# A change to a kernel

A Trainium2 kernel in raw Bass. Each change is traced through the code before it is run; then its result is given, and at the end why.

## The inputs

The reference program's inputs, by name, type and shape:

~~~text
L0_attn_hidden_states: float32 [1, 2048, 256]
L0_attn_w_qkv: float32 [768, 256]
L0_attn_w_o: float32 [256, 256]
L0_ffn_Wg: float32 [16, 256]
L0_ffn_balance_bias: float32 [16]
L0_ffn_W1: float32 [16, 256, 128]
L0_ffn_W2: float32 [16, 128, 256]
L1_attn_W: float32 [256, 768]
L1_attn_b: float32 [768]
L1_ffn_w_router: float32 [256, 16]
L1_ffn_we1: float32 [16, 256, 128]
L1_ffn_we3: float32 [16, 256, 128]
L1_ffn_we2: float32 [16, 128, 256]
L1_ffn_ws1: float32 [256, 512]
L1_ffn_ws3: float32 [256, 512]
L1_ffn_ws2: float32 [512, 256]
~~~

## The kernel

This version passes the check below. Parts that the changes do not touch are left out, as marked.

~~~python
from contextlib import ExitStack
import concourse.bass as bass
from concourse import mybir
ALU = mybir.AluOpType
ACT = mybir.ActivationFunctionType
F32 = mybir.dt.float32
BF16 = mybir.dt.bfloat16
I32 = mybir.dt.int32
U32 = mybir.dt.uint32
AX_X = mybir.AxisListType.X
P = 128
S = 2048
D = 256
T = S // P
KH = D // P
CH = 512
C = S // CH
TC = CH // P
# ... lines 19 to 22 left out
E = 16
HID = 128
HS = 512
TOP0, TOP1 = 2, 4
# ... lines 27 to 32 stand in the diff
PARTS = 3
Q_PART = [0, 0, 0, 1, 1, 2]
# ... lines 35 to 39 left out
class Steps:
    def __init__(self, eng, sem):
        self.eng, self.sem, self.n = eng, sem, 0
    def __call__(self, instruction):
        instruction.then_inc(self.sem, 1)
        self.n += 1
    def sync(self):
        self.eng.wait_ge(self.sem, self.n)
    def then(self, instruction):
        self(instruction)
        self.sync()
class Memory:
    def __init__(self, nc, ctx):
        self.nc, self.ctx = nc, ctx
    def sb(self, name, shape, dt=F32):
        return self.ctx.enter_context(self.nc.sbuf_tensor(name, shape, dt))
    def ps(self, name, shape, dt=F32):
        return self.ctx.enter_context(self.nc.psum_tensor(name, shape, dt))
    def sem(self, name):
        return self.ctx.enter_context(self.nc.semaphore(name))
    def scratch(self, name, shape, dt=F32):
        return self.nc.dram_tensor(name, shape, dt, kind="Internal").ap()
# ... lines 62 to 74 left out
def norm_stats(dve, step, x, stat, c, std_wanted):
    tiles = range(c * TC, (c + 1) * TC)
# ... lines 77 to 82 left out
    dve.tensor_scalar(stat["var"][:, c * TC:(c + 1) * TC], stat["mv"][:, c * TC:(c + 1) * TC, 1], EPS, None,
                      ALU.add).then_inc(std_wanted, 1)
# ... lines 85 to 89 left out
def route(dve, step, r, scores, top, tiles, eps, factor, masks_ready, ranks_ready, ranks, slots_ready, ranks_read=None):
# ... lines 91 to 125 left out
    count, before, total, rank = r["count"], r["before"], r["total"], r["ps_rank"]
# ... lines 127 to 155 left out
    step.then(dve.tensor_tensor(count[:, :, :], rank.rearrange("p (i e) -> p e i", e=E),
                                before[:, :, :], ALU.add))
    yield
    for k in range(top):
        step.then(dve.tensor_tensor(r["any"][:, :, :], r["hot"][:, k, :, :],
# ... lines 161 to 167 stand in the diff
    yield
    step.then(dve.tensor_reduce(r["tilef"][:, 0:tiles], r["ended"][:, 0:tiles, :], AX_X, ALU.add))
    yield
    step.then(dve.tensor_scalar(r["tilef"][:, 0:tiles], r["tilef"][:, 0:tiles], float(E - 1), None, ALU.min))
    yield
    dve.tensor_copy(r["tile_e"][:, EPAD:EPAD + tiles], r["tilef"][:, 0:tiles]).then_inc(slots_ready, 1)
# ... lines 174 to 178 left out
PB = 4
def load_keys(eng, m, g, tokens, done):
    for t in range(TERMS):
        src = m.qk_parts[K_PART[t], D + g * HG * HD:D + (g + 1) * HG * HD, tokens]
        eng.dma_start(m.ks[g % 2][t * HD:(t + 1) * HD, :, tokens], src.rearrange("(h d) t -> d h t", d=HD)).then_inc(done, 16)
def load_queries(eng, m, g, c, done):
# ... lines 185 to 203 stand in the diff
    m.ident16 = m.sb("ident16", [P, P], BF16)
    m.ones_f = m.sb("ones_f", [P, P])
# ... lines 206 to 216 left out
    m.r = {
# ... lines 218 to 221 left out
        "total_i": m.sb("total_i", [P, E], I32), "end": m.sb("end", [P, E]),
        "slotf": m.sb("slotf", [P, TOP1, T]), "slot": m.sb("slot", [P, TOP1, T], U32),
        "ended": masks[0:1, :, :, :].rearrange("p k i e -> p (k i e)")[:, 0:NT1 * E].rearrange("p (t e) -> p t e", e=E),
        "tilef": m.sb("tilef", [1, NT1]), "tile_e": m.sb("tile_e", [1, EPAD + NT1 + 3 * EPAD], I32),
        "iota_e": m.iota_f[:, 0:E].unsqueeze(1), "iota_t": m.iota_f, "ones_e": m.ones_f[:, 0:E],
# ... lines 227 to 235 stand in the diff
FIRST_ROWS = 10
LOAD_AHEAD = 4
ROW_COST, TURN_COST, EXP_COST = 0.1, 1.0, 0.2
def attention_plan():
# ... lines 240 to 254 left out
    for n, pair in enumerate(pairs):
# ... lines 256 to 274 left out
    plan, done, debt = [], 0, 0.0
# ... lines 276 to 298 left out
    for slot in range(NT0 + 3):
# ... lines 300 to 316 left out
def stage_first(nc, m, a):
# ... lines 318 to 324 left out
    with ExitStack() as ctx:
        l = Memory(nc, ctx)
        qs, ks = m.qs, m.ks
        NPB = 6
# ... lines 329 to 333 left out
        XB = 4
        xs = l.sb("moe0_xs", [P, XB, D])
# ... lines 336 to 340 left out
        ys = l.sb("moe0_ys", [P, XB, D])
        yg = l.sb("moe0_yg", [P, 2, TOP0, D])
        ps_st = [l.ps(f"ps_st{b}", [P, 2, CH]) for b in range(2)]
        NSM = 3
        ps_row = [l.ps(f"ps_row{b}", [P, CH]) for b in range(NSM)]
        ps_o = l.ps("ps_o", [P, CH])
# ... lines 347 to 351 left out
        xt = m.xt
        xn, stat = m.xn, m.stat
        split = probs[:, NPB // 2:NPB, :, :].rearrange("p b h t -> p (b h t)").bitcast(BF16).rearrange(
            "p (b r t) -> p b r t", b=PB, r=PARTS)
        ps_t = [ps_row[b][:, 0:D].rearrange("p (k t) -> p k t", k=KH) for b in range(2)]
# ... lines 357 to 362 left out
        x_first = [l.sem(f"a_x_in{c}") for c in range(C)]
# ... lines 364 to 371 left out
        masks_ready, slots_ready = l.sem("a_masks_ready"), l.sem("a_slots_ready")
        consts, consts16, zero_ready = l.sem("a_consts"), l.sem("a_consts16"), l.sem("a_zero_ready")
        k_in = [l.sem(f"b_k_in{b}") for b in range(2)]
        q_in = [l.sem(f"b_q_in{c}") for c in range(C)]
# ... lines 376 to 380 left out
        step_sem, pool_sem = l.sem("b_dve"), l.sem("b_pool")
        dispatched = l.sem("b_dispatched")
        x_in = [l.sem(f"moe0_x_in{b}") for b in range(XB)]
        y_out = [l.sem(f"moe0_y_out{b}") for b in range(XB)]
        h_used, hid_ready = l.sem("moe0_h_used"), l.sem("moe0_hid_ready")
        masked = l.sem("b_masked")
        gathered = [l.sem(f"moe0_gathered{b}") for b in range(2)]
        summed = l.sem("moe0_summed")
# ... lines 389 to 396 left out
        def _(sp):
# ... lines 398 to 402 left out
            for c in range(C):
                sp.dma_start(m.x[:, c * TC:(c + 1) * TC, :],
                             a["x"][0, c * CH:(c + 1) * CH, :].rearrange("(i p) d -> p i d", p=P)).then_inc(x_first[c], 16)
            sp.wait_ge(consts16, 1)
            sp.dma_start(ks[0][KROWS:MROWS, :, :].rearrange("r h (j t) -> r (h j) t", t=P),
                         m.ones16[0:PARTS, :].unsqueeze(1).to_broadcast([PARTS, HG * T, P])).then_inc(ones_in[0], 16)
            for n in range(4 * C):
# ... lines 410 to 416 stand in the diff
                    rows_out(0, 0)
            load_first_group(sp, m, C - 1)
            sp.wait_ge(qk_done, 4 * C)
            sp.dma_start(ks[1][KROWS:MROWS, :, :].rearrange("r h (j t) -> r (h j) t", t=P),
                         m.ones16[0:PARTS, :].unsqueeze(1).to_broadcast([PARTS, HG * T, P])).then_inc(ones_in[1], 16)
# ... lines 422 to 445 left out
        def _(pool):
            step = Steps(pool, pool_sem)
# ... lines 448 to 452 left out
            step(pool.affine_select(out=m.ident[:, :], in_=m.ident[:, :], compare_op=ALU.not_equal, fill=1.0,
                                    base=0, pattern=[[-1, P]], channel_multiplier=1))
            step(pool.iota(m.iota_i[:, 0:P], [[1, P]], base=0, channel_multiplier=0))
            pool.wait_ge(zero_ready, 1)
            step(pool.affine_select(out=m.before_f[:, :], in_=m.ones_f[:, :], compare_op=ALU.is_gt, fill=0.0,
                                    base=0, pattern=[[1, P]], channel_multiplier=-1))
            step(pool.affine_select(out=m.within[:, :].rearrange("p (e i) -> p e i", i=T),
                                    in_=m.ones_f[:, 0:1].unsqueeze(2).to_broadcast([P, E, T]),
                                    compare_op=ALU.is_gt, fill=0.0, base=0, pattern=[[0, E], [1, T]],
                                    channel_multiplier=0))
# ... lines 463 to 481 left out
            for u in plan:
                if u[0] == "exp":
# ... lines 484 to 498 left out
                    if k >= TC * c:
# ... lines 500 to 502 left out
                        pool.affine_select(out=corner, in_=corner, compare_op=ALU.is_ge, fill=keep, base=0,
                                           pattern=[[0, 2], [1, P]], channel_multiplier=-1).then_inc(masked, 1)
# ... lines 505 to 507 left out
                elif u[0] == "h":
# ... lines 509 to 513 left out
                    pool.tensor_tensor(hid[:, j % 2, :], h_tanh[:, j % 2, :], h_copy[:, j % 2, :],
                                       ALU.mult).then_inc(hid_ready, 1)
                elif u[0] == "y":
                    j = u[1]
                    pool.wait_ge(row_used, used(row_of["y", j]))
                    pool.dma_start(m.yd0[j * P:(j + 1) * P, :], ys[:, j % XB, :]).then_inc(y_out[j % XB], 16)
                elif u[0] == "fetch":
                    i = u[1]
                    if i == 0:
                        for b in range(XB):
                            pool.wait_ge(y_out[b], 16 * len(range(b, NT0, XB)))
                    if i >= 2:
                        pool.wait_ge(summed, (i - 1) * TOP0)
                    for k in range(TOP0):
                        pool.indirect_dma_start(out=yg[:, i % 2, k, :], out_offset=None, in_=m.yd0,
                                                in_offset=bass.IndirectOffsetOnAxis(m.r["slot"][:, k, i:i + 1], 0)
                                                ).then_inc(gathered[i % 2], 16)
        @block.scalar
        def _(act):
            def copy_output(at):
                g, c = exps[at][1:3]
                act.wait_ge(pv_done, (at + 1) // 2)
                act.copy(m.o_t[:, g, c * CH:(c + 1) * CH], ps_o[:, :]).then_inc(o_copied, 1)
# ... lines 537 to 540 left out
            act.dma_start(bias, a["balance_bias"].unsqueeze(0).to_broadcast([P, E])).then_inc(b_in, 16)
# ... lines 542 to 545 left out
            def turned_tokens(c):
                for i in range(c * TC, (c + 1) * TC):
                    act.wait_ge(t_done, i + 1)
                    act.copy(xt[:, :, i * P:(i + 1) * P], ps_t[i % 2]).then_inc(xt_ready, 1)
            def values_and_gate(c):
                for i in range(c * TC, (c + 1) * TC):
                    act.wait_ge(v_done, i + 1)
                    act.copy(m.v_all[:, i, :, 0:HD], ps_v[i % 2][:, 0:D].rearrange("p (h d) -> p h d", d=HD))
                    act.copy(scores[:, i, :], ps_v[i % 2][:, D:D + E]).then_inc(v_copied, 1)
# ... lines 555 to 561 stand in the diff
            root(0)
            turned_tokens(0)
# ... lines 564 to 586 left out
            for u in plan:
                if u[0] == "exp":
                    g, c, k = u[1:4]
# ... lines 590 to 596 stand in the diff
                    act.activation(probs[:, at % NPB, :, off:CH], ps_st[at % 2][:, :, off:CH], ACT.Exp,
                                   scale=HD ** -0.5).then_inc(exp_done, 1)
# ... lines 599 to 601 left out
                elif u[0] == "h":
                    j = u[1]
                    act.wait_ge(row_done, row_of["h", j] + 1)
                    if j >= 2:
                        act.wait_ge(hid_ready, j - 1)
                    bank = ps_row[row_of["h", j] % NSM]
                    act.activation(h_tanh[:, j % 2, :], bank[:, 0:HID], ACT.Tanh, scale=0.5)
                    act.copy(h_copy[:, j % 2, :], bank[:, 0:HID]).then_inc(h_used, 1)
            copy_output(len(exps) - 1)
        @block.vector
        def _(dve):
            step = Steps(dve, step_sem)
            turned, reduced, n = 0, 0, -1
            def rest_of(n):
# ... lines 616 to 618 left out
                dve.tensor_tensor(rest[:, n % 2, :], ps_qk[n % 2], split[:, n % PB, 0, :],
                                  ALU.subtract).then_inc(rest_ready, 1)
# ... lines 621 to 628 left out
            def before_plan():
# ... lines 630 to 648 left out
                dve.tensor_tensor(scores[:, :, :], scores[:, :, :], bias.unsqueeze(1).to_broadcast([P, T, E]),
                                  ALU.add).then_inc(logit_ready, 1)
# ... lines 651 to 671 left out
            for u in plan:
# ... lines 673 to 693 left out
                bank = ps_row[n % NSM]
# ... lines 695 to 733 left out
        def _(pe):
# ... lines 735 to 821 left out
            for u in plan:
# ... lines 823 to 828 left out
                if u[0] == "exp":
                    g, c, k, pair = u[1:]
# ... lines 831 to 853 left out
                bank = ps_row[n % NSM]
                if u[0] == "max":
# ... lines 856 to 858 left out
                    for at, (h, i, j, w) in enumerate(pieces):
                        cols = bank[:, at * w:(at + 1) * w]
# ... lines 861 to 873 left out
                elif u[0] == "x":
# ... lines 875 to 883 left out
                    pe.wait_ge(x_in[j % XB], 16 * (j // XB + 1))
# ... lines 885 to 893 left out
                elif u[0] == "g":
                    j = u[1]
                    bank_free(n)
                    pe.wait_ge(hid_ready, j + 1)
# ... lines 898 to 908 left out
def rolled(eng, lag, tiles, unroll, tick, ahead=lambda j: None):
    start = -(-(lag + 2) // unroll) * unroll
    stop = start + (tiles - start) // unroll * unroll
    for j in range(start):
        if j % unroll == 0:
            ahead(j)
        tick(j, j % unroll)
    with eng.Fori(start, stop, unroll) as j:
        ahead(j)
        for u in range(unroll):
            tick(j + u, u)
    for j in range(stop, tiles + lag):
        if j % unroll == 0:
            ahead(j)
        tick(j, j % unroll)
# ... lines 924 to 937 stand in the diff
        hid_t = l.sb("moe1_hid_t", [P, 2, P])
        ys = l.sb("moe1_ys", [P, U, D])
        yg = l.sb("moe1_yg", [P, YG, top, D])
        ps_x = [l.ps(f"moe1_ps_x{b}", [P, KH, P]) for b in range(2)]
        ps_h = [l.ps(f"moe1_ps_h{b}", [P, W1]) for b in range(2)]
        ps_g = [l.ps(f"moe1_ps_g{b}", [P, P]) for b in range(2)]
# ... lines 944 to 957 stand in the diff
        def since(j, n):
            return not isinstance(j, int) or j >= n
        @block.sync
        def _(sp):
            def tick(j, u):
# ... lines 963 to 974 stand in the diff
                             m.x[:, i:i + OUT, :]).then_inc(stored, 16)
            sp.wait_ge(stored, 16 * T // OUT)
        @block.scalar
        def _(act):
            def tick(j, u):
                if there(j):
# ... lines 981 to 984 left out
                    act.copy(xs_t[:, b, :, :], ps_x[b][:, :, :]).then_inc(x_copied, 1)
                j = j - 1
                if there(j):
                    b = (u - 1) % 2
                    act.wait_ge(h_done, j + 1)
                    if since(j, 2):
# ... lines 991 to 1001 stand in the diff
                    dve.wait_ge(act_done, j)
                    if since(j - 1, 2):
                        dve.wait_ge(g_turned, j - 2)
                    dve.tensor_tensor(hid[:, b, :], ps_h[b][:, HID:2 * HID], act_out[:, b, :],
                                      ALU.mult).then_inc(hid_ready, 1)
                if there(j - 2):
# ... lines 1008 to 1011 left out
                    dve.tensor_copy(hid_t[:, b, :], ps_g[b][:, :]).then_inc(g_copied, 1)
                if there(j - 3):
                    b = (u - 3) % 2
                    dve.wait_ge(y_done, j - 2)
                    to = (u - 3) % U
                    if since(j - 3, U):
                        dve.wait_ge(y_out[to], (j - 3 - to) * (16 // U))
# ... lines 1019 to 1044 stand in the diff
            experts = []
            def load_experts(j):
                experts[:] = nc.values_load_multi_w_load_instructions(
                    m.r["tile_e"][0:1, bass.ds(j + (EPAD - U), U + BODY)], engines=[mybir.EngineType.PE], min_val=0,
                    max_val=E - 1, skip_runtime_bounds_check_because=IN_RANGE)[1]
            def tick(j, u):
                if there(j):
                    b = u % 2
                    pe.wait_ge(x_in[u % U], (j - u % U) * (16 // U) + 16)
# ... lines 1054 to 1058 left out
                if there(j - 1):
# ... lines 1060 to 1062 left out
                    if since(j - 1, 2):
                        pe.wait_ge(hid_ready, j - 2)
# ... lines 1065 to 1068 left out
                if there(j - 2):
                    b = u % 2
                    pe.wait_ge(hid_ready, j - 1)
                    if since(j - 2, 2):
                        pe.wait_ge(g_copied, j - 3)
                    pe.transpose(ps_g[b][:, :], hid[:, b, :], m.ident[:, :]).then_inc(g_turned, 1)
                if there(j - 3):
                    b = (u - 3) % 2
                    e = experts[U + u - 3]
                    pe.wait_ge(g_copied, j - 2)
                    if since(j - 3, 2):
                        pe.wait_ge(y_copied, j - 4)
# ... lines 1081 to 1105 stand in the diff
        ws3 = l.sb("ws3", [P, KH, HS])
        bias = l.sb("bias_qkv", [P, 3 * D])
        scores = l.sb("scores2", [P, T, E])
        peak = l.sb("peak", [P, T])
        gram = l.sb("gram", [P, KH, DP])
# ... lines 1111 to 1115 left out
        t1, t2 = l.sb("t1", [P, 2 * D]), l.sb("t2", [P, D])
        bq = m.bq
# ... lines 1118 to 1125 stand in the diff
        rec = l.sb("rec", [P, 2, NH])
# ... lines 1127 to 1145 stand in the diff
        square_ready, root_ready = l.sem("e_square_ready"), l.sem("e_root_ready")
        a_done, gate_ready, b_done, hid_ready = l.sem("e_a_done"), l.sem("e_gate_ready"), l.sem("e_b_done"), l.sem("e_hid_ready")
        ab = [ps_ab, ps_t]
        r["ps_rank"], r["ps_count"] = ps_o[:, 0, :], ps_o[:, 1, :]
        block = ctx.enter_context(nc.Block())
        units = [(c, s) for c in range(C) for s in range(HS // P)]
        @block.sync
        def _(sp):
# ... lines 1154 to 1156 left out
            sp.dma_start(bias[:, :], a["b_attn"].unsqueeze(0).to_broadcast([P, 3 * D])).then_inc(b_in, 16)
            sp.dma_start(ws1[:, :, :], a["ws1"].rearrange("(k p) o -> p k o", p=P)).then_inc(s_in, 16)
            sp.dma_start(ws3[:, :, :], a["ws3"].rearrange("(k p) o -> p k o", p=P)).then_inc(s_in, 16)
            sp.dma_start(m.ws2[:, :, :], a["ws2"].rearrange("(k p) o -> p k o", p=P)).then_inc(m.tail_in, 16)
            sp.dma_start(m.w13[:, :, :, :], a["we13"].rearrange("(k p) (e h) -> p k e h", p=P, e=E)).then_inc(m.moe1_w_in, 16)
# ... lines 1162 to 1175 stand in the diff
                act.wait_ge(std_wanted, c + 1)
                act.activation(stat["std"][:, c * TC:(c + 1) * TC], stat["var"][:, c * TC:(c + 1) * TC],
                               ACT.Sqrt).then_inc(std_ready, 1)
            def copy_turned(c, tiles):
                for i in tiles:
                    i += c * TC
                    act.wait_ge(t_done, i + 1)
                    act.copy(xt[:, :, i * P:(i + 1) * P],
                             ps_t[i % 2][:, 0:D].rearrange("p (k t) -> p k t", k=KH)).then_inc(xt_ready, 1)
            for i in range(T + 1):
                if i < T:
# ... lines 1187 to 1189 left out
                    act.copy(heads_t[:, i % 2, :, :], ps_back[i % 2]).then_inc(back_copied, 1)
# ... lines 1191 to 1197 left out
            copy_turned(C - 1, range(TC))
            act.wait_ge(logit_ready, 1)
# ... lines 1200 to 1206 stand in the diff
                    act.activation(root[:, :], square[:, :], ACT.Sqrt).then_inc(root_ready, 1)
                act.wait_ge(a_done, n + 1)
                if n >= 2:
                    act.wait_ge(hid_ready, n - 1)
                act.activation(gate[:, n % 2, :], ab[n % 2][0][:, :], ACT.Silu).then_inc(gate_ready, 1)
        @block.vector
        def _(dve):
            step = Steps(dve, step_sem)
            def normalize(i):
# ... lines 1216 to 1222 left out
                dve.tensor_tensor(heads[:, i % 2, :, :], by_head[:, :, 0:HD],
                                  rec[:, i % 2, :].unsqueeze(2).to_broadcast([P, NH, HD]),
                                  ALU.mult).then_inc(heads_ready, 1)
            for i in range(T + 2):
                if i < T:
                    normalize(i)
                if i >= 2:
                    dve.wait_ge(w_done, i - 1)
                    dve.tensor_tensor(m.x[:, i - 2, :], ps_w, m.x[:, i - 2, :], ALU.add).then_inc(added, 1)
# ... lines 1232 to 1234 left out
                    if (i - 1) % TC == 0:
                        cs = slice(i - 1 - TC, i - 1)
                        dve.tensor_scalar(stat["var"][:, cs], stat["mv"][:, cs, 1], EPS, None,
                                          ALU.add).then_inc(std_wanted, 1)
# ... lines 1239 to 1253 left out
            step.then(dve.tensor_reduce(peak[:, :], ps_l[:, :, :], AX_X, ALU.max))
            dve.tensor_tensor(scores[:, :, :], ps_l[:, :, :], peak[:, :].unsqueeze(2).to_broadcast([P, T, E]),
                              ALU.subtract).then_inc(logit_ready, 1)
            dve.wait_ge(exp_ready, 1)
            step.then(dve.tensor_reduce(peak[:, :], scores[:, :, :], AX_X, ALU.add))
# ... lines 1259 to 1264 stand in the diff
            def gated(n):
                c, s = units[n]
                dve.wait_ge(gate_ready, n + 1)
                dve.wait_ge(b_done, n + 1)
                dve.tensor_tensor(hid[:, s, c * CH:(c + 1) * CH], ab[n % 2][1][:, :], gate[:, n % 2, :],
                                  ALU.mult).then_inc(hid_ready, 1)
            for n in range(BEFORE_NORMS):
                gated(n)
            dve.wait_ge(gram_copied, KH)
            for k in range(KH):
                dve.tensor_copy(sums[:, k, :], gram[:, k, D:DP].to_broadcast([P, P])).then_inc(gram_copied, 1)
# ... lines 1276 to 1287 left out
            dve.tensor_tensor(square[:, :], ps_ab[0][:, :], t1[:, :], ALU.add).then_inc(square_ready, 1)
# ... lines 1289 to 1292 left out
            dve.tensor_tensor(kv[:, :], ps_o[:, 0, :], kv[:, :], ALU.add).then_inc(norms_read, 1)
# ... lines 1294 to 1302 left out
            step.then(dve.tensor_tensor(t2[:, :], t2[:, :], t1[:, 0:D], ALU.mult))
            step.then(dve.tensor_tensor(kv[:, :], kv[:, :], t2[:, :], ALU.mult))
            step(dve.tensor_tensor(bq[:, :], bias[:, 0:D], kv[:, :], ALU.mult))
            step.then(dve.tensor_scalar(t2[:, :], kv[:, :], float(TOP1 + 1), None, ALU.mult))
            step(dve.tensor_tensor(wq[:, :, :], w[:, :, 0:D], t2[:, :].unsqueeze(1).to_broadcast([P, KH, D]), ALU.mult))
# ... lines 1308 to 1313 stand in the diff
                pe.wait_ge(xn_ready, c + 1)
                for i in range(c * TC, (c + 1) * TC):
# ... lines 1316 to 1357 left out
                            pe.wait_ge(ones_ready, 1)
                        turn_and_score(j // TC - 1)
# ... lines 1360 to 1366 stand in the diff
            mm.then_inc(gram_done, 1)
            pe.wait_ge(s_in, 32)
            def shared(n):
                c, s = units[n]
# ... lines 1371 to 1376 left out
                if n >= 2:
                    pe.wait_ge(hid_ready, n - 1)
# ... lines 1379 to 1384 left out
            pe.wait_ge(hid_ready, BEFORE_NORMS)
            pe.wait_ge(gram_copied, 2 * KH)
# ... lines 1387 to 1393 left out
            pe.wait_ge(slots_ready, 1)
# ... lines 1395 to 1403 left out
            shared(BEFORE_NORMS)
            pe.wait_ge(norms_read, 1)
# ... lines 1406 to 1416 stand in the diff
            m.xn = m.o_t[:, NG // 2:NG, :].rearrange("p g (i d) -> p (g i) d", d=D)
            m.v_all = l.sb("v_all", [P, T, NH, HD + 1])
            m.qs = [l.sb(f"qs{c}", [MROWS, HG, CH], BF16) for c in range(C)]
            m.ks = [l.sb("ks0", [MROWS, HG, S], BF16)]
            m.xt = l.sb("xt_ks1", [P, KH, S])
            m.ks.append(m.xt[0:MROWS, :, :].rearrange("p k s -> p (k s)").bitcast(BF16).rearrange(
# ... lines 1423 to 1431 stand in the diff
        m.xt2 = m.sb("xt2", [P, KH, S])
        m.hid_s = m.o_t
        m.bq = m.sb("bq", [P, D])
        m.w13 = m.sb("w13", [P, KH, E, 2 * HID])
# ... lines 1436 to 1441 stand in the diff
def kernel(L0_attn_hidden_states, L0_attn_w_qkv, L0_attn_w_o, L0_ffn_Wg, L0_ffn_balance_bias, L0_ffn_W1, L0_ffn_W2,
           L1_attn_W, L1_attn_b, L1_ffn_w_router, L1_ffn_we1, L1_ffn_we3, L1_ffn_we2, L1_ffn_ws1, L1_ffn_ws3,
# ... lines 1444 to 1464 left out
~~~

## The check

Each version is built for the chip and then run in the instruction-level simulator with its race detector on. The run must end, and the outputs must be finite and agree with the reference within bounds. A version can fail by a data race, a semaphore race, a deadlock, NaN or inf, wrong values, a read of memory that it has not written, or a refusal by the build. The simulator fills memory that was never written with NaN and refuses most reads of bytes that still belong to an earlier tile.

## Change 1, to the kernel above

~~~diff
--- before.py
+++ after.py
@@ -27,6 +27,9 @@
 NT0 = S * TOP0 // P + E - 1
 NT1 = S * TOP1 // P + E - 1
 EPAD = 8
+XW = D + 2
+YRING = 4
+YG = 8
 IN_RANGE = "the routing counts from zero and takes the minimum with E - 1"
 EPS = 1e-5
 NEG = -1e30
@@ -161,7 +164,14 @@
                                     count[:, :, :].rearrange("p e i -> p i e"), ALU.mult))
         yield
         step.then(dve.tensor_reduce(r["slotf"][:, k, :], r["any"][:, :, :], AX_X, ALU.add))
-        dve.tensor_copy(r["slot"][:, k, :], r["slotf"][:, k, :]).then_inc(slots_ready, 1)
+        if "home" not in r:
+            dve.tensor_copy(r["slot"][:, k, :], r["slotf"][:, k, :]).then_inc(slots_ready, 1)
+        else:
+            step.then(dve.tensor_copy(r["slot"][:, k, :], r["slotf"][:, k, :]))
+            step.then(dve.tensor_scalar(r["place"][:, k, :], r["slot"][:, k, :].bitcast(I32), YRING * P - 1, None,
+                                        ALU.bitwise_and))
+            dve.tensor_tensor(r["place"][:, k, :], r["home"][:, k, :], r["place"][:, k, :],
+                              ALU.subtract).then_inc(slots_ready, 1)
         yield
     step.then(dve.tensor_tensor(r["ended"][:, 0:tiles, :], r["end"][0:1, :].unsqueeze(1).to_broadcast([1, tiles, E]),
                                 r["iota_t"][0:1, 0:tiles].unsqueeze(2).to_broadcast([1, tiles, E]), ALU.is_le))
@@ -185,19 +195,22 @@
     for t in range(TERMS):
         src = m.qk_parts[Q_PART[t], g * HG * HD:(g + 1) * HG * HD, c * CH:(c + 1) * CH]
         eng.dma_start(m.qs[c][t * HD:(t + 1) * HD, :, :], src.rearrange("(h d) t -> d h t", d=HD)).then_inc(done, 16)
+def parts_written(eng, m, n):
+    eng.wait_ge(m.parts_out[n % len(m.parts_out)], 16 * (n // len(m.parts_out) + 1))
 def load_first_group(eng, m, c):
     for n in range(4 * c, 4 * c + 4):
-        eng.wait_ge(m.parts_out[n], 16)
+        parts_written(eng, m, n)
     load_keys(eng, m, 0, slice(c * CH, (c + 1) * CH), m.first_in[c])
     load_queries(eng, m, 0, c, m.first_in[c])
 CLEAR = 16
 HEAD = 11
 TURNED = 16
 def clear(eng, m, buf, first, last, done):
+    width = buf.shape[1]
     for at in range(first, last, CLEAR):
         n = min(CLEAR, last - at)
         eng.dma_start(buf.rearrange("(j p) d -> p j d", p=P)[:, at:at + n, :],
-                      m.zeros[:, :].unsqueeze(1).to_broadcast([P, n, D])).then_inc(done, 16)
+                      m.zeros[:, 0:width].unsqueeze(1).to_broadcast([P, n, width])).then_inc(done, 16)
 def common(nc, m):
     m.x = m.sb("x_res", [P, T, D])
     m.ident = m.sb("ident", [P, P])
@@ -227,9 +240,9 @@
         "within": m.within, "before16": m.before16, "ones16": m.ones16,
     }
     m.xd0 = m.scratch("xd0", [NT0 * P, D])
-    m.xd1 = m.scratch("xd1", [NT1 * P, D])
+    m.xd1 = m.scratch("xd1", [NT1 * P, XW])
     m.yd0 = m.scratch("yd0", [NT0 * P, D])
-    m.yd1 = m.scratch("yd1", [NT1 * P, D])
+    m.yd1 = m.scratch("yd1", [YRING * P + S * TOP1, D])
     m.qk_parts = m.scratch("qk_parts", [PARTS, 2 * D, S], BF16)
 TURN_AHEAD = 5
 RANKS_AT = 18
@@ -410,7 +423,7 @@
                 c, o = n // 4, n % 4
                 sp.wait_ge(low_ready, n + 1)
                 sp.dma_start(m.qk_parts[:, o * P:(o + 1) * P, c * CH:(c + 1) * CH].rearrange("r p t -> p r t"),
-                             split[:, n % PB, :, :]).then_inc(m.parts_out[n], 16)
+                             split[:, n % PB, :, :]).then_inc(m.parts_out[n % len(m.parts_out)], 16)
                 if c > 0 and o == 1:
                     load_first_group(sp, m, c - 1)
                 if n == 4 * C - 3:
@@ -555,7 +568,7 @@
             def high_and_mid(n):
                 act.wait_ge(qk_done, n + 1)
                 if n >= PB:
-                    act.wait_ge(m.parts_out[n - PB], 16)
+                    parts_written(act, m, n - PB)
                 act.copy(split[:, n % PB, 0, :], ps_qk[n % 2]).then_inc(high_ready, 1)
                 act.wait_ge(rest_ready, n + 1)
                 act.copy(split[:, n % PB, 1, :], rest[:, n % 2, :]).then_inc(mid_ready, 1)
@@ -590,7 +603,7 @@
                     off = max(0, k - TC * c) * P
                     if at == NPB // 2:
                         for n in range(4 * C - PB, 4 * C):
-                            act.wait_ge(m.parts_out[n], 16)
+                            parts_written(act, m, n)
                     act.wait_ge(st_done, at + 1)
                     if at >= NPB:
                         act.wait_ge(pv_done, (at - NPB) // 2 + 1)
@@ -924,14 +937,15 @@
 def stage_experts(nc, m, out):
     tiles, top, xd, yd = NT1, TOP1, m.xd1, m.yd1
     W1 = 2 * HID
-    YG = 4
     OUT = 2
-    U = 4
+    U = YRING
     BODY = 16
     with ExitStack() as ctx:
         l = Memory(nc, ctx)
         w1, w2 = m.w13, m.we2
-        xs = l.sb("moe1_xs", [P, U, D])
+        xs = l.sb("moe1_xs", [P, U, XW])
+        ring = l.sb("moe1_ring", [P, U], I32)
+        home = l.sb("moe1_home", [P, tiles], I32)
         xs_t = l.sb("moe1_xs_t", [P, 2, KH, P])
         act_out = l.sb("moe1_act", [P, 2, HID])
         hid = l.sb("moe1_hid", [P, 2, HID])
@@ -944,14 +958,14 @@
         ps_y = [l.ps(f"moe1_ps_y{b}", [P, D]) for b in range(2)]
         x_in = [l.sem(f"moe1_x_in{b}") for b in range(U)]
         y_out = [l.sem(f"moe1_y_out{b}") for b in range(U)]
-        gathered = [l.sem(f"moe1_gathered{b}") for b in range(YG)]
+        fetched, stored = m.fetched, m.stored
+        pool_sem, home_ready = l.sem("moe1_pool"), l.sem("moe1_home_ready")
         x_turned, x_copied = l.sem("moe1_x_turned"), l.sem("moe1_x_copied")
         h_done, act_done, hid_ready = l.sem("moe1_h_done"), l.sem("moe1_act_done"), l.sem("moe1_hid_ready")
         g_turned, g_copied = l.sem("moe1_g_turned"), l.sem("moe1_g_copied")
         y_done, y_copied = l.sem("moe1_y_done"), l.sem("moe1_y_copied")
         summed = l.sem("moe1_summed")
-        tail_done, tail_added, bias_added = l.sem("tail_done"), l.sem("tail_added"), l.sem("bias_added")
-        stored = l.sem("stored")
+        tail_done, tail_added = l.sem("tail_done"), l.sem("tail_added")
         block = ctx.enter_context(nc.Block())
         def there(j):
             return not isinstance(j, int) or 0 <= j < tiles
@@ -963,12 +977,9 @@
                 if there(j):
                     if since(j, U):
                         sp.wait_ge(x_turned, j - (U - 1))
+                        sp.wait_ge(home_ready, j - (U - 1))
                     sp.dma_start(xs[:, u % U, :], xd[bass.ds(j * P, P), :]).then_inc(x_in[u % U], 16)
-                k = j - 2 * U
-                if there(k):
-                    sp.wait_ge(y_copied, k + 1)
-                    sp.dma_start(yd[bass.ds(k * P, P), :], ys[:, u % U, :]).then_inc(y_out[u % U], 16)
-            rolled(sp, 2 * U, tiles, BODY, tick)
+            rolled(sp, 0, tiles, BODY, tick)
             for i in range(0, T, OUT):
                 sp.wait_ge(summed, (i + OUT) * top)
                 sp.dma_start(out[0, i * P:(i + OUT) * P, :].rearrange("(i p) d -> p i d", p=P),
@@ -991,11 +1002,16 @@
                         act.wait_ge(hid_ready, j - 1)
                     act.activation(act_out[:, b, :], ps_h[b][:, 0:HID], ACT.Silu).then_inc(act_done, 1)
             rolled(act, 1, tiles, BODY, tick)
+            for b in range(U):
+                act.wait_ge(y_out[b], 16 * len(range(b, tiles, U)))
+            for i in range(T):
+                if i >= YG:
+                    act.wait_ge(summed, (i - YG + 1) * top)
+                act.dma_start(yg[:, i % YG, :, :],
+                              yd[(U + i * top) * P:(U + (i + 1) * top) * P, :].rearrange("(k p) d -> p k d", p=P)
+                              ).then_inc(fetched[i % YG], 16)
         @block.vector
         def _(dve):
-            dve.tensor_tensor(m.x[:, :, :], m.x[:, :, :], m.bq[:, :].unsqueeze(1).to_broadcast([P, T, D]),
-                              ALU.add).then_inc(bias_added, 1)
-            dve.wait_ge(bias_added, 1)
             def tick(j, u):
                 if there(j - 1):
                     b = (u - 1) % 2
@@ -1019,26 +1035,32 @@
                     dve.tensor_copy(ys[:, to, :], ps_y[b][:, :]).then_inc(y_copied, 1)
             rolled(dve, 3, tiles, BODY, tick)
             for i in range(T):
-                dve.wait_ge(tail_done, i + 1)
-                dve.scalar_tensor_tensor(m.x[:, i, :], ps_h[i % 2][:, 0:D], 1.0 / (TOP1 + 1), m.x[:, i, :],
-                                         ALU.mult, ALU.add).then_inc(tail_added, 1)
-                dve.wait_ge(tail_added, i + 1)
-                dve.wait_ge(gathered[i % YG], 16 * top * (i // YG + 1))
+                t = i - TAIL_FIRST
+                if t >= 0:
+                    dve.wait_ge(tail_done, t + 1)
+                    dve.scalar_tensor_tensor(m.x[:, i, :], ps_h[t % 2][:, 0:D], 1.0 / (TOP1 + 1), m.x[:, i, :],
+                                             ALU.mult, ALU.add).then_inc(tail_added, 1)
+                    dve.wait_ge(tail_added, t + 1)
+                dve.wait_ge(fetched[i % YG], 16 * (i // YG + 1))
                 for k in range(top):
                     dve.scalar_tensor_tensor(m.x[:, i, :], yg[:, i % YG, k, :], m.r["weight"][:, i, k:k + 1],
                                              m.x[:, i, :], ALU.mult, ALU.add).then_inc(summed, 1)
                     dve.wait_ge(summed, i * top + k + 1)
         @block.gpsimd
         def _(pool):
-            for b in range(U):
-                pool.wait_ge(y_out[b], 16 * len(range(b, tiles, U)))
-            for i in range(T):
-                if i >= YG:
-                    pool.wait_ge(summed, (i - YG + 1) * top)
-                for k in range(top):
-                    pool.indirect_dma_start(out=yg[:, i % YG, k, :], out_offset=None, in_=yd,
-                                            in_offset=bass.IndirectOffsetOnAxis(m.r["slot"][:, k, i:i + 1], 0)
-                                            ).then_inc(gathered[i % YG], 16)
+            step = Steps(pool, pool_sem)
+            step.then(pool.iota(ring[:, :], [[P, U]], base=0, channel_multiplier=1))
+            for j in range(tiles + 3):
+                if j < tiles:
+                    pool.wait_ge(x_in[j % U], 16 * (j // U + 1))
+                    pool.tensor_tensor(home[:, j:j + 1], xs[:, j % U, D + 1:XW].bitcast(I32), ring[:, j % U:j % U + 1],
+                                       ALU.add).then_inc(home_ready, 1)
+                k = j - 3
+                if k >= 0:
+                    pool.wait_ge(home_ready, k + 1)
+                    pool.wait_ge(y_copied, k + 1)
+                    pool.indirect_dma_start(out=yd, out_offset=bass.IndirectOffsetOnAxis(home[:, k:k + 1].bitcast(U32), 0),
+                                            in_=ys[:, k % U, :], in_offset=None).then_inc(y_out[k % U], 16)
         @block.tensor
         def _(pe):
             pe.wait_ge(m.moe1_w_in, 32)
@@ -1081,25 +1103,28 @@
                     pe.matmul(ps_y[b][:, :], hid_t[:, b, :], w2[:, bass.ds(e, 1), :],
                               start=True, stop=True).then_inc(y_done, 1)
             rolled(pe, 3, tiles, BODY, tick, load_experts)
-            pe.wait_ge(m.tail_in, 16)
             pe.wait_ge(hid_ready, tiles)
-            for i in range(T):
-                if i >= 2:
-                    pe.wait_ge(tail_added, i - 1)
+            for i in range(TAIL_FIRST, T):
+                t = i - TAIL_FIRST
+                if t >= 2:
+                    pe.wait_ge(tail_added, t - 1)
                 for s in range(HS // P):
-                    pe.matmul(ps_h[i % 2][:, 0:D], m.hid_s[:, s, i * P:(i + 1) * P], m.ws2[:, s, :],
+                    pe.matmul(ps_h[t % 2][:, 0:D], m.hid_s[:, s, i * P:(i + 1) * P], m.ws2[:, s, :],
                               start=(s == 0), stop=False)
                 for k in range(KH):
-                    mm = pe.matmul(ps_h[i % 2][:, 0:D], m.xt2[:, k, i * P:(i + 1) * P], m.wq[:, k, :],
+                    mm = pe.matmul(ps_h[t % 2][:, 0:D], m.xt2[:, k, i * P:(i + 1) * P], m.wq[:, k, :],
                                    start=False, stop=(k == KH - 1))
                 mm.then_inc(tail_done, 1)
+TAIL_FIRST = 10
 BEFORE_NORMS = 13
 GRAM_FIRST = 8
 def stage_second(nc, m, a):
     with ExitStack() as ctx:
         l = Memory(nc, ctx)
         DP = D + 1
-        xn = l.sb("xn2", [P, T, DP])
+        xn = l.sb("xn2", [P, T, XW])
+        home = l.sb("home", [P, TOP1, T], I32)
+        place = l.sb("place", [P, TOP1, T], I32)
         w = l.sb("w_attn", [P, KH, 3 * D])
         wr = l.sb("w_router", [P, KH, E])
         ws1 = l.sb("ws1", [P, KH, HS])
@@ -1118,8 +1143,10 @@
         gate = l.sb("gate", [P, 2, CH])
         xt, hid, wq = m.xt2, m.hid_s, m.wq
         ps_t = [l.ps(f"ps_t2{b}", [P, CH]) for b in range(2)]
-        ps_g = [l.ps(f"ps_gram{b}", [P, DP]) for b in range(KH)]
-        ps_l = l.ps("ps_l2", [P, T, E])
+        banks_g = [l.ps(f"ps_gram{b}", [P, CH]) for b in range(KH)]
+        ps_g = [b[:, 0:DP] for b in banks_g]
+        bank_l = l.ps("ps_l2", [P, CH])
+        ps_l = bank_l[:, 0:T * E].rearrange("p (i e) -> p i e", e=E)
         ps_ab = [l.ps(f"ps_ab{b}", [P, CH]) for b in range(2)]
         ps_o = l.ps("ps_o2", [P, 2, D])
         wo = l.sb("wo", [P, KH, D])
@@ -1127,19 +1154,23 @@
         heads = l.sb("heads", [P, 2, NH, HD])
         heads_t = l.sb("heads_t", [P, 2, KH, P])
         ps_turn = [b[:, :].rearrange("p (g t) -> p g t", g=NG) for b in ps_ab]
-        ps_back = [b[:, 0:D].rearrange("p (k t) -> p k t", k=KH) for b in ps_g]
+        ps_back = [b[:, 0:D].rearrange("p (k t) -> p k t", k=KH) for b in banks_g]
+        ps_tail = [*banks_g, bank_l, ps_o[:, :, :].rearrange("p i d -> p (i d)"), *ps_t, *ps_ab][0:TAIL_FIRST // 2]
         ps_w = ps_o[:, 0, :]
         wo_in, turned, rec_ready = l.sem("c_wo_in"), l.sem("c_turned"), l.sem("c_rec_ready")
         heads_ready, back, back_copied = l.sem("c_heads_ready"), l.sem("c_back"), l.sem("c_back_copied")
         w_done, added = l.sem("c_w_done"), l.sem("c_added")
         stat, r = m.stat, dict(m.r)
+        r["home"], r["place"] = home, place
+        home_ready, pool_sem = l.sem("e_home_ready"), l.sem("e_pool")
+        tail_done, tail_added = l.sem("e_tail_done"), l.sem("e_tail_added")
         w_in, b_in, s_in = l.sem("e_w_in"), l.sem("e_b_in"), l.sem("e_s_in")
         std_wanted, std_ready, step_sem = l.sem("e_std_wanted"), l.sem("e_std_ready"), l.sem("e_dve")
         ones_ready = l.sem("e_ones_ready")
         xn_ready, t_done, xt_ready, l_done = l.sem("e_xn_ready"), l.sem("e_t_done"), l.sem("e_xt_ready"), l.sem("e_l_done")
         logit_ready, exp_ready = l.sem("e_logit_ready"), l.sem("e_exp_ready")
         masks_ready, ranks_ready, slots_ready = l.sem("e_masks_ready"), l.sem("e_ranks_ready"), l.sem("e_slots_ready")
-        dispatched = l.sem("e_dispatched")
+        dispatched = m.dispatched
         gram_done, gram_copied = l.sem("e_gram_done"), l.sem("e_gram_copied")
         gw_done, prod_ready, norms_done = l.sem("e_gw_done"), l.sem("e_prod_ready"), l.sem("e_norms_done")
         norms_read = l.sem("e_norms_read")
@@ -1162,14 +1193,23 @@
             sp.dma_start(m.we2[:, :, :], a["we2"].rearrange("e p d -> p e d")).then_inc(m.moe1_w_in, 16)
         @block.gpsimd
         def _(pool):
+            step = Steps(pool, pool_sem)
             pool.memset(xn[:, :, D:DP], 1.0).then_inc(ones_ready, 1)
+            pool.iota(home[:, :, :], [[P, TOP1], [TOP1 * P, T]], base=YRING * P, channel_multiplier=1).then_inc(home_ready, 1)
             pool.wait_ge(m.cleared[1], 16 * -(-NT1 // CLEAR))
             for k in range(TOP1):
                 pool.wait_ge(slots_ready, k + 1)
-                for i in range(T):
-                    pool.indirect_dma_start(out=m.xd1, out_offset=bass.IndirectOffsetOnAxis(r["slot"][:, k, i:i + 1], 0),
-                                            in_=xn[:, i, 0:D], in_offset=None).then_inc(dispatched, 16)
-            pool.wait_ge(dispatched, 16 * TOP1 * T)
+                for half in range(2):
+                    tiles = slice(half * T // 2, (half + 1) * T // 2)
+                    if k:
+                        pool.wait_ge(dispatched[half], 16 * k * T // 2)
+                    step.then(pool.tensor_copy(xn[:, tiles, DP:XW].bitcast(I32), place[:, k, tiles].unsqueeze(2)))
+                    for i in range(T)[tiles]:
+                        pool.indirect_dma_start(out=m.xd1, in_=xn[:, i, :], in_offset=None,
+                                                out_offset=bass.IndirectOffsetOnAxis(r["slot"][:, k, i:i + 1], 0)
+                                                ).then_inc(dispatched[half], 16)
+            for half in range(2):
+                pool.wait_ge(dispatched[half], 16 * TOP1 * T // 2)
         @block.scalar
         def _(act):
             def root_of(c):
@@ -1200,7 +1240,7 @@
             act.activation(scores[:, :, :], scores[:, :, :], ACT.Exp).then_inc(exp_ready, 1)
             act.wait_ge(gram_done, 1)
             for k in range(KH):
-                act.copy(gram[:, k, :], ps_g[k][:, :]).then_inc(gram_copied, 1)
+                act.copy(gram[:, k, :], ps_g[k]).then_inc(gram_copied, 1)
             for n in range(len(units)):
                 if n == BEFORE_NORMS:
                     act.wait_ge(square_ready, 1)
@@ -1259,6 +1299,7 @@
             step.then(dve.reciprocal(peak[:, :], peak[:, :]))
             step.then(dve.tensor_tensor(scores[:, :, :], scores[:, :, :],
                                         peak[:, :].unsqueeze(2).to_broadcast([P, T, E]), ALU.mult))
+            dve.wait_ge(home_ready, 1)
             for _ in route(dve, step, r, scores, TOP1, NT1, 0.0, TOP1 / (TOP1 + 1), masks_ready, ranks_ready, 1,
                            slots_ready):
                 pass
@@ -1308,6 +1349,14 @@
             step.sync()
             for n in range(BEFORE_NORMS, len(units)):
                 gated(n)
+            step.then(dve.tensor_tensor(m.x[:, :, :], m.x[:, :, :], bq[:, :].unsqueeze(1).to_broadcast([P, T, D]),
+                                        ALU.add))
+            for b, bank in enumerate(ps_tail):
+                dve.wait_ge(tail_done, b + 1)
+                pair = m.x[:, 2 * b:2 * b + 2, :]
+                step(dve.scalar_tensor_tensor(pair, bank[:, :].rearrange("p (i d) -> p i d", d=D), 1.0 / (TOP1 + 1), pair,
+                                              ALU.mult, ALU.add))
+            step.sync()
         @block.tensor
         def _(pe):
             def turn_and_score(c):
@@ -1360,7 +1409,7 @@
             turn_and_score(C - 1)
             for i in range(T):
                 for k in range(KH):
-                    mm = pe.matmul(ps_g[k][:, :], xn[:, i, k * P:(k + 1) * P], xn[:, i, :],
+                    mm = pe.matmul(ps_g[k], xn[:, i, k * P:(k + 1) * P], xn[:, i, 0:DP],
                                    start=(i == 0), stop=(i == T - 1))
                 if i == GRAM_FIRST:
                     route_ranks(pe, r, masks_ready).then_inc(ranks_ready, 1)
@@ -1406,11 +1455,22 @@
             pe.wait_ge(square_ready, 1)
             for n in range(BEFORE_NORMS + 1, len(units)):
                 shared(n)
+            pe.wait_ge(m.tail_in, 16)
+            pe.wait_ge(hid_ready, len(units))
+            for b, bank in enumerate(ps_tail):
+                for i in (2 * b, 2 * b + 1):
+                    cols = bank[:, i % 2 * D:(i % 2 + 1) * D]
+                    for s in range(HS // P):
+                        pe.matmul(cols, m.hid_s[:, s, i * P:(i + 1) * P], m.ws2[:, s, :], start=(s == 0), stop=False)
+                    for k in range(KH):
+                        mm = pe.matmul(cols, xt[:, k, i * P:(i + 1) * P], wq[:, k, :], start=False, stop=(k == KH - 1))
+                mm.then_inc(tail_done, 1)
 def two_layers(nc, a, out):
     with ExitStack() as ctx:
         m = Memory(nc, ctx)
         common(nc, m)
         m.cleared = [m.sem(f"cleared{layer}") for layer in range(2)]
+        m.fetched, m.stored = [m.sem(f"moe1_fetched{b}") for b in range(YG)], m.sem("stored")
         m.o_t = m.sb("o_t", [P, NG, S])
         with ExitStack() as attention:
             l = Memory(nc, attention)
@@ -1423,9 +1483,9 @@
                 "p (h s) -> p h s", h=HG))
             m.w1 = l.sb("moe0_w1", [P, KH, E, HID])
             m.w2 = l.sb("moe0_w2", [P, E, D])
-            m.zeros = l.sb("zeros", [P, D])
+            m.zeros = l.sb("zeros", [P, XW])
             m.zero16 = l.sb("zero16", [P, P], BF16)
-            m.parts_out = [l.sem(f"parts_out{n}") for n in range(4 * C)]
+            m.parts_out = [l.sem(f"parts_out{n}") for n in range(2 * PB)]
             m.first_in = [l.sem(f"first_in{c}") for c in range(C)]
             m.moe0_w_in = l.sem("moe0_w_in")
             stage_first(nc, m, a)
@@ -1436,6 +1496,7 @@
         m.we2 = m.sb("we2", [P, E, D])
         m.ws2 = m.sb("ws2", [P, HS // P, D])
         m.wq = m.sb("wq", [P, KH, D])
+        m.dispatched = [m.sem(f"e_dispatched{half}") for half in range(2)]
         m.tail_in, m.moe1_w_in = m.sem("tail_in"), m.sem("moe1_w_in")
         stage_second(nc, m, a)
         stage_experts(nc, m, out)
~~~

### Trace

1. Hunks, in order.
   - Constants: XW=258, YRING=4, YG=8.
   - `route`: a "home" branch writes `r["place"]`, and `slots_ready` moves to its last instruction.
   - `parts_written`: `parts_out` becomes a ring of 8; SP's increment and ACT's waits follow it.
   - `clear`: width taken from `buf.shape[1]`.
   - Scratch: `xd1` is [79*128, 258]; `yd1` is [512+8192, 256].
   - `stage_experts`: `xs` widened, `ring` and `home` added, SP's `tick` only loads, ACT fetches `yg`, Pool scatters `ys`, bias add removed, tail starts at tile 10, `tail_in` wait removed.
   - `stage_second`: `xn` is 258 wide, `home`/`place` added, whole PSUM banks, `ps_tail`, dispatch in halves, bias add and tail for tiles 0 to 9.
   - `two_layers`: `fetched`, `stored` and `dispatched` made outside the stages; `zeros` is 258 wide.

2. `parts_out` ring. DMA n increments semaphore n%8; the wait is 16*(n//8+1). Can DMA 8 add to semaphore 0 while a wait for DMA 0 is open? ACT's `high_and_mid(4)` waits for DMA 0, and `high_and_mid(8)` follows on ACT. SP issues DMA 8 only after `low_ready` 9, which lies behind that high and mid work. So DMA 0 has landed before DMA 8 is issued. SP's own waits: at n=5 it waits for 0..3 at 16, before issuing 8; at n=9 for 4..7 at 16, before issuing 12; at n=13 for 8..11 at 32; last for 12..15 at 32. ACT's late wait for 12..15 asks 32. Each value has one meaning, so the ring holds.

3. Route arithmetic. `home` has pattern `[[P, TOP1], [TOP1 * P, T]]` and base 512: home = 512 + 128k + 512i + p. Its largest value is 512+384+7680+127 = 8703, the last row of `yd1`. `place` = home - (slot & 511), between 1 and 8703, so never negative. The Trainium skill's VectorE page on scalar operands says raw-bit mode keeps AND exact and the fp32 ALU is exact below 2^24; both integer steps qualify. Each operation is separated by `step.then`, and `dve.wait_ge(home_ready, 1)` precedes `route`. `slots_ready` now fires on `place`, after `slot` was synced. Stage one's `r` has no "home" in the printed use, so it keeps the old path.

4. Dispatch. Pool copies `place[:, k, tiles].unsqueeze(2)`, shape [128,8,1], into `xn[:, tiles, DP:XW].bitcast(I32)`, the same shape, column 257. `step.then` completes it before the eight scatters read `xn[:, i, :]`. For k=1 the half first waits `dispatched[half]` at 16*1*16//2 = 128 = 8*16, all that was issued on it; for k=3, 384; at the end 512. No overwrite meets a pending read.
   The row also includes column 256. Who orders the Pool memset before the DMA? Pool does not wait `ones_ready` itself, but PE does before scoring (`pe.wait_ge(ones_ready, 1)`, in a loop only partly printed), and scores lead to DVE's logits, routing and `slots_ready`. The order is transitive. PE's gram product reads `xn[:, i, 0:DP]`, columns 0..256, disjoint from the tag column Pool rewrites.

5. Zeroing. `xd1` rows are cleared with width 258 from `m.zeros`; five DMAs cover 79 tiles, matching the wait 16*5. The line that fills `m.zeros` is left out, so whether it covers 258 columns rests on that line. Small growths of SBUF here are 8 bytes.

6. Expert slot recovery. `ring[p,u]` = 128u + p. Row j*128+p has slot & 511 = 128(j%4)+p, so tag + ring returns home exactly. A padding row has tag 0 and gets row 128(j%4)+p, in the spare 512 rows. Are indices unique in one scatter? Real homes are distinct and at least 512; spare ones differ by p. Tiles k and k+4 may share spare rows: DVE's `wait_ge(y_out[to], (j - 3 - to) * (16 // U))` makes tile k+4's copy wait for scatter k, and Pool's `y_copied` wait places scatter k+4 after that copy. At tile 4 it asks 16; at tile 76, 16*19=304. Ordered.
   The int32 add on GpSimd is legal and native by the Trainium skill's GPSIMD page; operands are in SBUF and `ring` is synced by `step.then`.

7. `xs` reuse and deadlock. SP's load j waits `x_turned` and `home_ready` at j-3, so tile j-4 was both turned and read for its tag. Pool at iteration j writes home j, then blocks on `y_copied` for tile j-3. PE produces y of j-3 in tick j, which needs x of tile j; that load needs home of j-4, already made. DVE's copy of j-3 needs scatter j-7, issued at Pool iteration j-4. So no cycle. At the end, Pool iterations 79..81 scatter 76..78. `rolled(sp, 0, 79, 16, ...)` gives start 16, stop 64, remainder 64..78: all 79 loads, none beyond. Pool waits `home_ready` k+1 before the DMA reads `home` column k.

8. Fetch. ACT waits all `y_out[b]`: 320, 320, 320, 304. That is the full DMA count, so the data landed. Its source rows (4+4i)*128 onward match home, with k outer and p inner. Slot i%8 is refilled only after `summed` (i-7)*4; `fetched` 16*(i//8+1) then has one meaning. The issuer is ACT, an ordinary HWDGE load.

9. PSUM in `stage_second`. Printed tensors: `ps_t` 2, `banks_g` 2, `bank_l` 1, `ps_ab` 2, `ps_o` 1: eight banks of 2 KiB, 16 KiB. `ps_tail` takes g0, g1, l, o, t0. Could `ps_t[0]` still be read? The last unit, 15, uses `ps_t`; ACT's Silu read precedes `gate_ready`, DVE's multiply follows and increments `hid_ready`, and PE waits `hid_ready` at 16. Printed DVE reads of `ps_o` and `ps_l` precede `gated(15)`.
   Two groups share one bank: the second `start` clears the bits of the first. Does it lose a sum? The first group is already complete and the skill's PSUM page says only bits are cleared, so its data stays. DVE reads after `tail_done` b+1 and PE never returns to that bank.

10. Tail operands. `wq` and `bq` are followed by `step.sync()` before the last `gated` calls, so `hid_ready` 16 covers `wq` for PE. `xt` was filled earlier, `ws2` by the new `tail_in` wait, which also covers the experts stage later on the same PE. `m.x` gets the bias under `step.then`, then five disjoint pairs, then `step.sync()`. In experts, t = i-10 runs 0..5: PE waits `tail_added` t-1, DVE waits `tail_done` t+1; the two agree. Tiles 0..9 are added once only, and the bias once.

11. Space. `yg` grows from 16 to 32 KiB per partition. The large printed tensors live in experts are `x_res` 16, `xt2` 16, `w13` 32, `we2` 16, `ws2` 4, `wq` 2, `bq` 1, `o_t` 32 (four groups, as `hid_s` takes s up to 3), about 119 KiB; the stage itself adds about 45. That leaves some 40 KiB of 208 for the left-out constants, so a refusal looks unlikely, though the full total cannot be formed.

12. Weighing. No step met a fault. The riskiest new access is the indirect scatter into `yd1`, where spare rows repeat every four tiles; DVE's `y_out` wait followed by `pool.wait_ge(y_copied, k + 1)` closes it. Residual doubt lies in the left-out fill of `zeros` and builder limits. The forecast is a pass.

Verdict before the run: it passes the check (chance of passing: 83 in 100).

### Result

The version passed the check. It also gave the right result on a Trainium2 chip.

## Why change 1 passed

A near version produced NaN or inf:

~~~text
NonfiniteError: xn2 has 128 nan elements, 0.3875968992248062%
~~~

From that version to this one (the hunks that bear on the fault; 12 others are left out):

~~~diff
--- before.py
+++ after.py
@@ -240,5 +243,5 @@
     m.xd1 = m.scratch("xd1", [NT1 * P, XW])
     m.yd0 = m.scratch("yd0", [NT0 * P, D])
-    m.yd1 = m.scratch("yd1", [S * TOP1 + YRING * P, D])
+    m.yd1 = m.scratch("yd1", [YRING * P + S * TOP1, D])
     m.qk_parts = m.scratch("qk_parts", [PARTS, 2 * D, S], BF16)
 TURN_AHEAD = 5
@@ -1008,5 +1009,5 @@
                     act.wait_ge(summed, (i - YG + 1) * top)
                 act.dma_start(yg[:, i % YG, :, :],
-                              yd[i * top * P:(i + 1) * top * P, :].rearrange("(k p) d -> p k d", p=P)
+                              yd[(U + i * top) * P:(U + (i + 1) * top) * P, :].rearrange("(k p) d -> p k d", p=P)
                               ).then_inc(fetched[i % YG], 16)
         @block.vector
@@ -1049,5 +1050,5 @@
         def _(pool):
             step = Steps(pool, pool_sem)
-            step.then(pool.iota(ring[:, :], [[P, U]], base=S * top, channel_multiplier=1))
+            step.then(pool.iota(ring[:, :], [[P, U]], base=0, channel_multiplier=1))
             for j in range(tiles + 3):
                 if j < tiles:
@@ -1195,5 +1196,5 @@
             step = Steps(pool, pool_sem)
             pool.memset(xn[:, :, D:DP], 1.0).then_inc(ones_ready, 1)
-            pool.iota(home[:, :, :], [[P, TOP1], [TOP1 * P, T]], base=-S * TOP1, channel_multiplier=1).then_inc(home_ready, 1)
+            pool.iota(home[:, :, :], [[P, TOP1], [TOP1 * P, T]], base=YRING * P, channel_multiplier=1).then_inc(home_ready, 1)
             pool.wait_ge(m.cleared[1], 16 * -(-NT1 // CLEAR))
             for k in range(TOP1):
~~~

The easiest place to break is the tag in `xn[:, tiles, DP:XW].bitcast(I32)`. It is written as int32, but each row leaves through `in_=xn[:, i, :]`, an fp32 view, so the integer's bits must also form a finite fp32.

With `base=YRING * P`, `home` runs from 512 to 8703. Subtracting `slot & 511` leaves `place` between 1 and 8703: small positive integers, which read as fp32 subnormals. `base=0` for `ring` restores home exactly.

The near version used `base=-S * TOP1`. There `home` runs from -8192 to -1 and `place` from -8703 to -1, that is 0xFFFFDE01 to 0xFFFFFFFF. Every such pattern has all exponent bits set and a nonzero mantissa, so it is an fp32 NaN.

The message fits: 128 NaN are 0.3876% of 33024 = 128*258 elements, one per partition of one `xn[:, i, :]` row set, so likely the scatter's source. Its `ring` base of `S * top` made the rows correct, so the integers were sound; what that version does on a chip is not run.

The new base moves the spare rows first, and `yd[(U + i * top) * P:...]` follows. The rule comes from the message together with the code: in this simulator, a DMA source viewed as fp32 must be finite.

The trace in hindsight. The forecast was right. Step 3 decided it with "between 1 and 8703, so never negative"; the recount agrees. It used that sign only as integer arithmetic and never viewed the tag's bits as fp32, the one risk the near version met. 

Step 5 rested on the left-out fill of `m.zeros`, step 4 partly on a loop not fully printed, and step 11 on a partial space sum. The pass settles for the simulator that the kernel fits and that no unwritten column was read, and the chip run gave the right result.

To carry over. When a change stores an integer in a column of an fp32 tile that later moves under its fp32 view, work out the integer's range and check that none of its bit patterns is an fp32 NaN or inf; small negative int32 values are NaN.
